# A change to a kernel

A Trainium2 kernel in raw Bass. Each change is traced through the code before it is run; then its result is given, and at the end why.

## The inputs

From the reference program:

~~~python
kernel_name = 'mk_xattn_ffn_d1_seqx_r8_5c5219'
~~~

The reference program's inputs, by name, type and shape:

~~~text
x: float32 [1, 1024, 128]
ctx_1024: float32 [1, 6404, 128]
mask_BxS2_bf1: bool [1, 6404]
L0_xattn_Wq: float32 [128, 1024]
L0_xattn_Wk: float32 [128, 256]
L0_xattn_Wv: float32 [128, 256]
L0_xattn_Wo: float32 [1024, 128]
L0_xattn_rel_pos_bias: float32 [16, 384]
L0_ffn_weight: float32 [128, 128]
L0_ffn_aux_weight1: float32 [128, 128]
L0_ffn_aux_weight2: float32 [128, 128]
L0_ffn_bias: float32 [128]
~~~

## The kernel

This version passes the check below. Parts that the changes do not touch are left out, as marked.

~~~python
from contextlib import ExitStack
import concourse.bass as bass
from concourse import mybir
ALU = mybir.AluOpType
ACT = mybir.ActivationFunctionType
AX = mybir.AxisListType
F32 = mybir.dt.float32
F32R = mybir.dt.float32r
BF16 = mybir.dt.bfloat16
F16 = mybir.dt.float16
I32 = mybir.dt.int32
U8 = mybir.dt.uint8
P = 128
ROWS = 1024
KEYS = 6404
DM = 128
HEADS = 16
GROUPS = 4
REP = HEADS // GROUPS
D = 64
CLIP = 383
ALL_TILES = -(-KEYS // 256) * 2
KEYS_PAD = ALL_TILES * P
PAD_TILES = ALL_TILES - KEYS // P
TILES = -(-KEYS // P)
# ... lines 26 to 28 left out
SPARE_PARTS = 6
assert TILES * P % SPARE_PARTS == 0 and 2 * SPARE_PARTS <= QUERY_ITEMS
ITEM = 2 * P
CTX_PART = 512
CTX_PARTS = KEYS_PAD // CTX_PART
FILL = 4
SLOTS = 3
# ... lines 36 to 43 left out
HALVES = ROWS // UNIT
BLOCKS = UNIT // P
VCOLS = 2 * D + 1
# ... lines 47 to 53 left out
EPS = 1e-5
# ... lines 55 to 61 left out
A_BUFS = 3
# ... lines 63 to 65 left out
STEPS = HALVES * TILES
assert STEPS % S_BUFS == 0 and STEPS % 2 == 0 and P_BUFS % 2 == 0
LEAST = -3.0e38
LAG = 6
# ... lines 70 to 86 left out
assert all(sorted(tiles) == list(range(TILES)) for tiles in TILE_AT)
# ... lines 88 to 93 left out
def seek_order(u):
# ... lines 95 to 105 left out
    assert not near and not far
    return order, at
SEEK = [seek_order(u) for u in range(HALVES)]
ORDER = [order for order, _ in SEEK]
# ... lines 110 to 123 left out
assert all([ORDER[u][i] for i in FAR[u][:BLOCKS]] == [(r, FIRST_PIECE) for r in range(BLOCKS)] for u in range(HALVES))
# ... lines 125 to 127 left out
TABLE = max([t * P + u * UNIT + UNIT for u in range(HALVES) for t in BAND[u]]
            + [ORDER[u][i][1] * PIECE + ORDER[u][i][0] * P + u * UNIT + PIECE for u in range(HALVES) for i in NEAR[u]])
SHIFT = 17
# ... lines 131 to 135 left out
TURN = TILES - SHIFT
assert STEPS % 2 == 0 and TURN % 2 == 0
# ... lines 138 to 140 left out
POOL_STEPS = list(POOL_AT.values())
assert len(set(POOL_STEPS)) == len(POOL_STEPS)
LOW = []
for _s in range(0, STEPS, 2):
    LOW += [(_s, 1), (_s + 1, 1)] if _s in POOL_STEPS else [(_s, 2)]
LOW_DVE = [f for f, n in LOW if f not in POOL_STEPS]
LOW_AT, POOL_AFTER = {}, {}
for _f, _n in LOW:
    if _f not in POOL_STEPS:
# ... lines 150 to 155 stand in the diff
        scr = {"k": nc.dram_tensor("k_scr", [2, GROUPS * D, KEYS_PAD], F16, kind="Internal").ap(),
               "q": nc.dram_tensor("q_scr", [2, HEADS * D, ROWS], F16, kind="Internal").ap(),
               "bias": nc.dram_tensor("bias_scr", [HEADS, TABLE + P], F32, kind="Internal").ap(),
               "v": nc.dram_tensor("v_scr", [GROUPS, P, ALL_TILES * VCOLS], F16, kind="Internal").ap()}
# ... lines 160 to 169 stand in the diff
        self.hilo = ctx.enter_context(nc.sbuf_tensor("k_hilo", [P, kcols], F16))
        self.high = ctx.enter_context(nc.sbuf_tensor("k_high", [P, kcols], F16))
        self.seek = ctx.enter_context(nc.sbuf_tensor("k_seek", [P, kcols], F16))
        self.s_seek = [ctx.enter_context(nc.semaphore(f"a_ks{c}")) for c in range(LOADS)]
        self.s_scores = [ctx.enter_context(nc.semaphore(f"a_k{c}")) for c in range(LOADS)]
    def cols(self, c):
        return slice(c * LOAD, min((c + 1) * LOAD, TILES * P))
    def load_seek(self, sp, scr, g, c):
        sp.dma_start(self.seek[0:D, self.cols(c)], scr["k"][0, bass.ds(g * D, D), self.cols(c)]
                     ).then_inc(self.s_seek[c], 16)
    def load_scores(self, sp, scr, g, c):
        for part, to in enumerate((self.hilo[0:D, self.cols(c)], self.hilo[D:P, self.cols(c)])):
            sp.dma_start(to, scr["k"][part, bass.ds(g * D, D), self.cols(c)]
                         ).then_inc(self.s_scores[c], 16)
        sp.dma_start(self.high[0:D, self.cols(c)], scr["k"][0, bass.ds(g * D, D), self.cols(c)]
                     ).then_inc(self.s_scores[c], 16)
def layer_norm(dve, act, x, xc, sq, st, s_dve, s_act, base_dve, base_act, factor, role):
    mean, var, sd, rs = (st[:, i, :] for i in range(4))
    wide = x.shape
    if role == "act":
        act.wait_ge(s_dve, base_dve + 6)
        act.activation(sd, var, ACT.Sqrt).then_inc(s_act, 1)
        return
    dve.tensor_reduce(mean, x, AX.X, ALU.add).then_inc(s_dve, 1)
    dve.wait_ge(s_dve, base_dve + 1)
    dve.tensor_scalar(mean, mean, -1.0 / DM, None, ALU.mult).then_inc(s_dve, 1)
    dve.wait_ge(s_dve, base_dve + 2)
    dve.tensor_tensor(xc, x, mean.unsqueeze(2).to_broadcast(wide), ALU.add).then_inc(s_dve, 1)
    dve.wait_ge(s_dve, base_dve + 3)
    dve.tensor_tensor(sq, xc, xc, ALU.mult).then_inc(s_dve, 1)
    dve.wait_ge(s_dve, base_dve + 4)
    dve.tensor_reduce(var, sq, AX.X, ALU.add).then_inc(s_dve, 1)
    dve.wait_ge(s_dve, base_dve + 5)
    dve.tensor_scalar(var, var, 1.0 / DM, EPS, ALU.mult, ALU.add).then_inc(s_dve, 1)
    dve.wait_ge(s_act, base_act + 1)
    dve.reciprocal(rs, sd).then_inc(s_dve, 1)
    dve.wait_ge(s_dve, base_dve + 7)
    dve.tensor_scalar(rs, rs, factor, None, ALU.mult).then_inc(s_dve, 1)
    dve.wait_ge(s_dve, base_dve + 8)
    dve.tensor_tensor(xc, xc, rs.unsqueeze(2).to_broadcast(wide), ALU.mult).then_inc(s_dve, 1)
def project(nc, ins, scr, v_scale, keys):
    with ExitStack() as ctx:
        def sb(name, shape, dt):
            return ctx.enter_context(nc.sbuf_tensor(name, shape, dt))
        def sem(name):
            return ctx.enter_context(nc.semaphore(name))
        x = sb("x", [P, ROWS // P, DM], F32)
        xc = sb("xc", [P, ROWS // P, DM], F32)
        sq = sb("sq", [P, ROWS // P, DM], F32)
        st = sb("st", [P, 4, ROWS // P], F32)
        xT = sb("xT", [DM, ROWS], F32)
        ident = sb("ident", [P, P], F32)
        wk = sb("wk", [DM, GROUPS * D], F32)
        wv = sb("wv", [DM, GROUPS * D], F32)
        wq = sb("wq", [DM, HEADS * D], F32)
        cos_q = sb("cos_q", [P, ROWS // P, D], F32)
        sin_q = sb("sin_q", [P, ROWS // P, D], F32)
# ... lines 227 to 231 left out
        ctxT = sb("ctxT", [DM, KEYS_PAD], F32)
# ... lines 233 to 246 left out
        prod = ctx.enter_context(nc.psum_tensor("prod", [P, 2, 512], F32))
        turned = ctx.enter_context(nc.psum_tensor("turned", [P, 2, 512], F32))
        mask_row = sb("mask_row", [P, TILES * P], U8)
        row_const = sb("p_row_const", [P, 3], F32)
        v_ps = ctx.enter_context(nc.psum_tensor("v_ps", [P, 2, 512], F32))
# ... lines 252 to 254 left out
        s_w = sem("p_w")
# ... lines 256 to 259 left out
        s_ln = sem("p_ln")
        s_sqrt = sem("p_sqrt")
# ... lines 262 to 277 left out
        s_out = [sem(f"p_out{i}") for i in range(SLOTS)]
# ... lines 279 to 283 left out
        bias = sb("p_bias", [HEADS, TABLE + P], F32)
# ... lines 285 to 290 left out
        def after(eng, sem_, value):
            if value > 0:
                eng.wait_ge(sem_, value)
# ... lines 294 to 324 left out
        def _(sp):
            def load_context(c):
                cols = slice(c * CTX_PART, (c + 1) * CTX_PART)
                sp.dma_start(ctxT[:, cols], ins["ctxT"][:, cols]).then_inc(s_ctx[c], 16)
            def load_tables(i):
                tiles = TABLE_TILES[i]
                sp.dma_start(cos_k[:, tiles, :], ins["cos_k"][:, tiles, :]).then_inc(s_tab[i], 16)
                sp.dma_start(sin_k[:, tiles, :], ins["sin_k"][:, tiles, :]).then_inc(s_tab[i], 16)
            def store(f, dst, width):
                for part in range(2):
                    src = parts[:, f % SLOTS, part, :].rearrange("p (a n) -> p a n", a=dst(part).shape[1])
                    sp.dma_start(dst(part), src[:, :, 0:width]).then_inc(s_out[f % SLOTS], 16)
            def store_values(i):
                sp.wait_ge(s_vl, 2 * i + 2)
                sp.wait_ge(s_ones, 2 if i == KEY_ITEMS // 2 - 1 else 1)
                cols = slice(i * 4 * VCOLS, (i + 1) * 4 * VCOLS)
# ... lines 341 to 356 left out
            sp.dma_start(x[:, :, :], ins["x"]).then_inc(s_x, 16)
            sp.dma_start(ident[:, :], ins["ident"]).then_inc(s_x, 16)
            sp.dma_start(wk[:, :], ins["wk"]).then_inc(s_w, 16)
            sp.dma_start(wv[:, :], ins["wv"]).then_inc(s_w, 16)
            sp.dma_start(wq[:, :], ins["wq"]).then_inc(s_w, 16)
            sp.dma_start(mask_in[:, :], ins["mask_col"]).then_inc(s_mask, 16)
# ... lines 363 to 369 left out
            sp.dma_start(bias[:, :], ins["bias_ext"]).then_inc(s_bias, 16)
            sp.dma_start(row_const[:, :], ins["row_const"]).then_inc(s_spare, 16)
            sp.dma_start(mask_row[D:P, :], ins["mask_row"][:, 0:TILES * P].to_broadcast([D, TILES * P])
                         ).then_inc(s_spare, 16)
            sp.dma_start(cos_q[:, :, :], ins["cos_q"]).then_inc(s_late, 16)
            sp.dma_start(sin_q[:, :, :], ins["sin_q"]).then_inc(s_late, 16)
            sp.dma_start(valid[:, :], ins["valid"]).then_inc(s_late, 16)
# ... lines 377 to 380 left out
            for slot in range(SLOTS):
                sp.wait_ge(s_out[slot], 32 * len(range(slot, KEY_FILLS, SLOTS)))
            sp.wait_ge(s_rel, 2)
            sp.dma_start(scr["bias"], bias[:, :]).then_inc(s_bout, 16)
            with_values(queries, 0, None, values)
            sp.wait_ge(s_bout, 16)
            for slot in range(SLOTS):
                sp.wait_ge(s_out[slot], 32 * len(range(slot, fill_of(KEY_ITEMS + QUERY_ITEMS - 1) + 1, SLOTS)))
                sp.wait_ge(s_vout[slot], 16 * len(range(slot, KEY_ITEMS // 2, SLOTS)))
        @block.tensor
        def _(pe):
            def project_keys(n):
                pe.wait_ge(s_ctx[n * ITEM // CTX_PART], 16)
                after(pe, s_terms, n - 1)
                for t in range(2):
                    mm = pe.matmul(prod[:, n % 2, t * 256:(t + 1) * 256], ctxT[:, n * ITEM + t * P:n * ITEM + (t + 1) * P],
                                   wk[:, :], start=True, stop=True)
                mm.then_inc(s_proj, 1)
            def transpose_keys(n):
                pe.wait_ge(s_rot, n + 1)
                after(pe, s_lo, n - 1)
                for pair in range(2):
                    for t in range(2):
                        mm = pe.transpose(turned[:, n % 2, (pair * 2 + t) * P:(pair * 2 + t + 1) * P],
                                          rot[:, n % 2, t * 256 + pair * P:t * 256 + (pair + 1) * P],
                                          ident[:, :])
                mm.then_inc(s_turn, 1)
# ... lines 408 to 412 left out
            def transpose_queries(n):
                pe.wait_ge(s_rot, n + 1)
                pe.wait_ge(s_lo, n - 1)
                for pair in range(4):
                    cols = slice(pair * P, (pair + 1) * P)
                    mm = pe.transpose(turned[:, n % 2, cols], rot[:, n % 2, cols], ident[:, :])
                mm.then_inc(s_turn, 1)
            def project_values(v):
# ... lines 421 to 423 left out
                for t in range(2):
                    mm = pe.matmul(v_ps[:, v % 2, t * 256:(t + 1) * 256], ctxT[:, v * ITEM + t * P:v * ITEM + (t + 1) * P],
                                   wv[:, :], start=True, stop=True)
                mm.then_inc(s_v, 1)
            pe.wait_ge(s_w, 48)
# ... lines 429 to 439 left out
            pe.wait_ge(s_ln, 9)
            pe.wait_ge(s_scale, 1)
            for r in range(ROWS // P):
                pe.transpose(x_ps[:, r // 4, r % 4, :], xc[:, r, :], ident[:, :]).then_inc(s_xT, 1)
# ... lines 444 to 446 left out
        def _(dve):
            def terms(n, shape, cos, sin):
# ... lines 449 to 458 left out
                for a, b in ((0, 1), (1, 0)):
                    at = lead + (slice(a * D // 2, (a + 1) * D // 2),)
                    other = lead + (slice(b * D // 2, (b + 1) * D // 2),)
                    mm = dve.tensor_tensor(to[at], src[other], sin[at].to_broadcast(half), ALU.mult)
                mm.then_inc(s_terms, 1)
            def key_terms(n):
                if n * 2 in TABLE_STARTS:
                    dve.wait_ge(s_masked, 2 * TABLE_STARTS.index(n * 2) + 2)
# ... lines 467 to 471 left out
            def low(n):
# ... lines 473 to 475 left out
                dve.scalar_tensor_tensor(out=to[:, 1], in0=turned_of(n), scalar=scale[:, :], in1=to[:, 0],
                                         op0=ALU.mult, op1=ALU.subtract).then_inc(s_lo, 1)
# ... lines 478 to 482 left out
            def scales():
# ... lines 484 to 487 left out
                dve.wait_ge(s_w, 48)
# ... lines 489 to 492 left out
                dve.tensor_reduce(most[:, 3:4], largest[:, :], AX.X, ALU.max).then_inc(s_bnd, 1)
                dve.wait_ge(s_bnd, 4)
                dve.tensor_tensor(weighed[:, 0:1], most[:, 0:1], most[:, 3:4], ALU.mult).then_inc(s_bnd, 1)
                dve.tensor_tensor(weighed[:, 1:2], most[:, 1:2], most[:, 3:4], ALU.mult).then_inc(s_bnd, 1)
                dve.tensor_scalar(weighed[:, 2:3], most[:, 2:3], 1.0, None, ALU.mult).then_inc(s_bnd, 1)
# ... lines 498 to 501 left out
                dve.reciprocal(ratio[:, 0:1], bound[:, 0:1]).then_inc(s_scale, 1)
                dve.wait_ge(s_scale, 2)
                dve.tensor_tensor(ratio[:, 1:2], ratio[:, 0:1], bound[:, 2:3], ALU.mult).then_inc(s_scale, 1)
# ... lines 505 to 511 left out
                dve.reciprocal(ratio[:, 3:4], k_scale[:, :]).then_inc(s_scale, 1)
                dve.wait_ge(s_scale, 6)
                dve.tensor_scalar(q_scale[:, :], ratio[:, 3:4], SCALE, None, ALU.mult).then_inc(s_scale, 1)
# ... lines 515 to 517 left out
                dve.tensor_scalar(power[:, 1:2], power[:, 0:1], 2.0 ** -14, None, ALU.mult).then_inc(s_scale, 1)
                dve.wait_ge(s_scale, 9)
                dve.reciprocal(v_scale[:, :], power[:, 1:2]).then_inc(s_scale, 1)
                dve.wait_ge(s_scale, 10)
                dve.tensor_scalar(wv[:, :], wv[:, :], v_scale[:, :], None, ALU.mult).then_inc(s_wv, 1)
# ... lines 523 to 542 left out
        def _(act):
            def high(n):
# ... lines 545 to 548 left out
                if n % FILL == 0 or n >= KEY_ITEMS and (n - KEY_ITEMS) % FILL == 0:
                    after(act, s_out[f % SLOTS], f // SLOTS * 32)
# ... lines 551 to 559 left out
            def spare_rows(n):
                part = n - KEY_ITEMS
                if part < 2 * SPARE_PARTS:
                    to, cols = (keys.seek, keys.high)[part // SPARE_PARTS], TILES * P // SPARE_PARTS
                    cols = slice(part % SPARE_PARTS * cols, (part % SPARE_PARTS + 1) * cols)
                    act.activation(to[D:P, cols], mask_row[D:P, cols], ACT.Identity, scale=row_const[D:P, 0:1],
                                   bias=row_const[D:P, 1:2])
            def relative_bias():
                act.wait_ge(s_bias, 16)
                act.activation(far[:, :], bias[:, 0:1], ACT.Copy, scale=-SCALE).then_inc(s_rel, 1)
                act.wait_ge(s_rel, 1)
                act.activation(bias[:, :], bias[:, :], ACT.Identity, scale=SCALE, bias=far[:, :]).then_inc(s_rel, 1)
            layer_norm(None, act, x[:, :, :], xc[:, :, :], sq[:, :, :], st, s_ln, s_sqrt, 0, 0, 1.0, "act")
# ... lines 573 to 579 left out
        def _(pool):
            def mask_tables(i):
                tiles = TABLE_TILES[i]
                pool.wait_ge(s_tab[i], 32)
                for tab in (cos_k, sin_k):
                    pool.tensor_tensor(tab[:, tiles, :], tab[:, tiles, :], maskf[:, tiles].unsqueeze(2).to_broadcast(
                        [P, tiles.stop - tiles.start, D]), ALU.mult).then_inc(s_masked, 1)
            def rotate(n):
                pool.wait_ge(s_terms, n + 1)
                after(pool, s_turn, n - 1)
                pool.tensor_tensor(rot[:, n % 2, :], t_cos[:, n % 2, :], t_sin[:, n % 2, :], ALU.add
                                   ).then_inc(s_rot, 1)
            pool.memset(vst[:, :, :, :, ONES], 1.0).then_inc(s_ones, 1)
            pool.wait_ge(s_maskf, 1)
            for n in range(KEY_ITEMS + QUERY_ITEMS):
                for i in MASK_BEFORE.get(n, ()):
                    mask_tables(i)
                rotate(n)
            pool.wait_ge(s_late, 48)
            last = KEY_ITEMS // 2 - 1
            pool.wait_ge(s_vout[last % SLOTS], 16 * (last // SLOTS))
# ... lines 601 to 607 stand in the diff
        def sem(name):
            return ctx.enter_context(nc.semaphore(name))
        k_hilo, k_high, k_seek = keys.hilo, keys.high, keys.seek
        s_ks, s_k = keys.s_seek, keys.s_scores
        values = sb("values", [P, TILES, VCOLS], F16)
        table = sb("table", [P, 2, TABLE], F32)
        q_hihi = sb("q_hihi", [P, HALVES, UNIT], F16)
        q_low = sb("q_low", [P, HALVES, UNIT], F16)
        q_seek = sb("q_seek", [P, HALVES, UNIT], F16)
        prob = sb("prob", [P, P_BUFS, UNIT], F32)
# ... lines 618 to 624 left out
        ident = sb("aident", [P, P], F32)
# ... lines 626 to 630 left out
        s_ps = ctx.enter_context(nc.psum_tensor("s_ps", [P, S_BUFS, 512], F32))
        a_ps = ctx.enter_context(nc.psum_tensor("a_ps", [P, A_BUFS, 512], F32))
        o_ps = ctx.enter_context(nc.psum_tensor("o_ps", [P, 2, 512], F32))
# ... lines 634 to 642 left out
        s_near = sem("a_near")
        s_after = sem("a_after")
        s_row = sem("a_row")
        s_max = sem("a_max")
        s_sc = sem("a_sc")
        s_band = sem("a_band")
        s_exp = sem("a_exp")
        s_lo = sem("a_lo")
        s_plo = sem("a_plo")
# ... lines 652 to 657 stand in the diff
                eng.wait_ge(sem_, value)
        def half_of(s):
            u, place = divmod(s, TILES)
            return u, place, TILE_AT[u][place]
        def ahead(h, s):
            return (h, s + LAG) if s + LAG < STEPS else (h + 1, s + LAG - STEPS)
        def buf(h, s):
            return (h * STEPS + s) % P_BUFS
        def unit(h, u):
            return h * 2 + u
        def read(eng, h, u, i):
            if i in NEAR[u]:
                eng.wait_ge(s_near, h * NEAR_PER_HEAD + u * len(NEAR[0]) + NEAR[u].index(i) + 1)
            else:
                eng.wait_ge(s_copy, h * FAR_PER_HEAD + u * len(FAR[0]) + FAR[u].index(i) + 1)
        def bank(u, i):
# ... lines 674 to 678 left out
        block = ctx.enter_context(nc.Block())
        @block.sync
        def _(sp):
            def load_seek_keys(g, loads, searched=None):
                for c in loads:
                    if searched is not None:
                        sp.wait_ge(s_seek, searched + LOAD_USED[c])
                    keys.load_seek(sp, scr, g, c)
            def load_keys(g, before):
                for c in KEYS_FIRST.values() if before is None else KEYS_ORDER:
                    lo, hi = c * LOAD_TILES, min((c + 1) * LOAD_TILES, TILES)
                    if before is not None:
                        sp.wait_ge(s_sc, before + KEYS_USED[c])
                        keys.load_scores(sp, scr, g, c)
                        sp.wait_ge(s_pv, before + KEYS_USED[c])
                    sp.dma_start(values[:, lo:hi, :],
                                 scr["v"][g, :, lo * VCOLS:hi * VCOLS].rearrange("p (t n) -> p t n", n=VCOLS)
                                 ).then_inc(s_val[c], 16)
            def query(h, part, u):
                return scr["q"][part, bass.ds(h * D, D), u * UNIT:(u + 1) * UNIT]
# ... lines 699 to 707 left out
            def load_table(h, b):
                sp.dma_start(table[:, b, :], sliding(scr["bias"], h)).then_inc(s_tab, 16)
            def load_head(h, new_group):
                sp.wait_ge(s_seek, (h * 2 - 1) * SEEKS)
                load_seek(h, 0)
                sp.wait_ge(s_pv, (h - 1) * STEPS + 1)
# ... lines 714 to 720 left out
                sp.wait_ge(s_sc, h * STEPS - TILES)
                load_query(h, 0)
                if new_group is not None:
                    load_keys(new_group, h * STEPS - TILES)
                sp.wait_ge(s_sc, h * STEPS)
                load_query(h, 1)
            sp.dma_start(row_const[:, :], ins["row_const"]).then_inc(s_c, 16)
            load_seek(0, 0)
            sp.dma_start(ident[:, :], ins["ident"]).then_inc(s_c, 16)
            sp.dma_start(mask_col[:, :], ins["mask_col"]).then_inc(s_c, 16)
            load_table(0, 0)
            load_query(0, 0)
            load_seek(0, 1)
            load_keys(0, None)
# ... lines 735 to 740 stand in the diff
            for j in range(SHIFT):
                seek(0, 0, TILES + j)
                seek(0, 1, j)
        def through_heads(slot):
            for h in range(HEADS):
                for s in range(STEPS):
                    slot(h, s, h + 1 < HEADS or s < TURN)
        def searched(h, s, more):
            x = s + SHIFT
# ... lines 750 to 754 left out
        def _(pe):
            def seek(h, u, j, groups, followed=True):
# ... lines 757 to 759 left out
                for i in SEEK_AT[u].get(j, []):
# ... lines 761 to 769 left out
                    elif i == row_place + 2:
                        pe.wait_ge(s_max, unit(h, u))
# ... lines 772 to 774 left out
                    pe.matmul(a_ps[:, bank(u, i), 0:w], q_seek[:, u, r * P:(r + 1) * P],
                              k_seek[:, c * PIECE:c * PIECE + w], start=True, stop=True).then_inc(s_seek, 1)
                if j == ROW_STEP:
                    pe.wait_ge(s_after, (unit(h, u) + 1) * AFTER_STEPS)
# ... lines 779 to 781 left out
                    for r in range(BLOCKS):
                        mm = pe.matmul(a_ps[:, row_place % A_BUFS, r * P:(r + 1) * P], negmax[:, r, :], ident_h[:, :],
                                       start=True, stop=True)
                    mm.then_inc(s_row, 1)
            def scores(h, s, groups):
                u, place, t = half_of(s)
                if place == 0:
                    pe.wait_ge(s_q[u], (h + 1) * 48)
                    pe.wait_ge(s_max, unit(h, u) + 1)
                if u == 0 and place in KEYS_FIRST:
                    pe.wait_ge(s_k[KEYS_FIRST[place]], groups * 48)
                after(pe, s_exp, h * STEPS + s - S_BUFS + 1)
                cols = slice(t * P, (t + 1) * P)
                pe.matmul(s_ps[:, s % S_BUFS, :], k_hilo[:, cols], q_hihi[:, u, :], start=True, stop=False)
                pe.matmul(s_ps[:, s % S_BUFS, :], k_high[:, cols], q_low[:, u, :], start=False, stop=True
                          ).then_inc(s_sc, 1)
            def products(h, s, groups):
                u, place, t = half_of(s)
                if s in POOL_STEPS:
                    pe.wait_ge(s_plo, h * len(POOL_STEPS) + POOL_STEPS.index(s) + 1)
                elif s in LOW_DVE:
                    pe.wait_ge(s_lo, h * len(LOW_DVE) + LOW_DVE.index(s) + 1)
# ... lines 804 to 807 left out
                for r in range(BLOCKS):
                    rows = slice(r * P, (r + 1) * P)
                    acc = o_ps[:, r // 2, (r % 2) * VCOLS:(r % 2 + 1) * VCOLS]
                    pe.matmul(acc, prob_hi[:, buf(h, s), rows, 1], values[:, t, :],
                              start=(place == 0 and r % 2 == 0), stop=False, skip_group_check=True)
                    mm = pe.matmul(acc[:, D:VCOLS], prob_lo[:, buf(h, s), rows], values[:, t, D:VCOLS],
                                   start=False, stop=(place == TILES - 1), skip_group_check=True)
                mm.then_inc(s_pv, 1)
# ... lines 816 to 828 left out
        def _(act):
            def seek(h, u, j):
                for i in SEEK_AT[u].get(j, []):
# ... lines 832 to 834 left out
                    act.wait_ge(s_seek, unit(h, u) * SEEKS + i + 1)
# ... lines 836 to 845 left out
                    act.activation(to, a_ps[:, bank(u, i), 0:w], ACT.Copy).then_inc(s_copy, 1)
                if j == ROW_STEP + 1:
                    act.wait_ge(s_row, unit(h, u) + 1)
                    act.activation(q_low[D:P, u, :], a_ps[D:P, ROW_PLACE[1 - u] % A_BUFS, :], ACT.Copy).then_inc(s_max, 1)
            def exponentials(h, s):
                u, place, t = half_of(s)
                if IN_BAND[u][place]:
                    act.wait_ge(s_band, h * BAND_PER_HEAD + BAND_STEPS.index(s) + 1)
                else:
                    act.wait_ge(s_sc, h * STEPS + s + 1)
# ... lines 856 to 858 left out
            def take_sums(h, u):
                act.wait_ge(s_pv, h * STEPS + (u + 1) * TILES)
                act.wait_ge(s_osum, unit(h, u) * 2 + 1)
# ... lines 862 to 876 left out
        def _(dve):
            def bias_of(h, first, w):
                return table[:, bass.ds(h % 2, 1), first:first + w].rearrange("p o n -> p (o n)")
            def take_near(h, u, i):
# ... lines 881 to 885 left out
                dve.wait_ge(s_seek, unit(h, u) * SEEKS + i + 1)
# ... lines 887 to 889 left out
            def take_best(h, u, i):
# ... lines 891 to 896 left out
                rows = [ORDER[u][piece][0] for piece in pieces]
                rows = slice(rows[0], rows[-1] + 1, max(rows[-1] - rows[0], 1))
                done = joins_before(h, u) + k
                read(dve, h, u, i)
                after(dve, s_best, done)
                dve.tensor_tensor(best[:, u, rows, 0:w], best[:, u, rows, 0:w], seen[:, done % SEEN_BUFS, 0:len(pieces), 0:w],
                                  ALU.max).then_inc(s_best, 1)
            def after_search(h, u, j):
                n = unit(h, u) * AFTER_STEPS
# ... lines 906 to 915 left out
                if j == TILES + JOIN_LAG:
# ... lines 917 to 919 left out
                    dve.tensor_reduce(near_top[:, u, :, FIRST_PIECE], best[:, u, :, 0:PIECE >> FOLDS], AX.X, ALU.max
                                      ).then_inc(s_after, 1)
                if j == TILES + JOIN_LAG + 1:
                    dve.wait_ge(s_near, h * NEAR_PER_HEAD + (u * len(NEAR[0])) + len(NEAR[u]))
                    dve.wait_ge(s_after, n + FOLDS + 1)
                    dve.tensor_reduce(top[:, 0, :], near_top[:, u, :, :], AX.X, ALU.max).then_inc(s_after, 1)
                    dve.wait_ge(s_after, n + FOLDS + 2)
                    after(dve, s_row, unit(h, u))
                    dve.tensor_scalar(negmax[:, :, ROW_NEGMAX_HI], top[:, 0, :], -PEN, -1.0 / TOP_HI, ALU.max, ALU.mult
                                      ).then_inc(s_after, 1)
                    dve.tensor_scalar(top[:, 1, :], top[:, 0, :], -PEN, -1.0 / TOP_LO, ALU.max, ALU.mult
                                      ).then_inc(s_after, 1)
                    dve.wait_ge(s_after, n + FOLDS + 4)
                    dve.scalar_tensor_tensor(out=negmax[:, :, ROW_NEGMAX_LO], in0=negmax[:, :, ROW_NEGMAX_HI],
                                             scalar=-TOP_HI / TOP_LO, in1=top[:, 1, :],
                                             op0=ALU.mult, op1=ALU.add).then_inc(s_after, 1)
# ... lines 936 to 947 left out
            def near_bias(h, s):
                u, place, t = half_of(s)
                if IN_BAND[u][place]:
                    if s == BAND_STEPS[0]:
                        dve.wait_ge(s_tab, (h + 1) * 16)
                    dve.wait_ge(s_sc, h * STEPS + s + 1)
                    dve.scalar_tensor_tensor(
                        out=s_ps[:, s % S_BUFS, :], in0=bias_of(h, t * P + u * UNIT, UNIT),
                        scalar=keep[:, t:t + 1], in1=s_ps[:, s % S_BUFS, :], op0=ALU.mult, op1=ALU.add
                    ).then_inc(s_band, 1)
            def low_parts(h, x):
                for first in LOW_AT.get(x, []):
                    n = 1 if first + 1 in LOW_DVE or first - 1 in POOL_STEPS else 2
                    bufs = slice(buf(h, first), buf(h, first) + n)
                    dve.wait_ge(s_exp, h * STEPS + first + n)
# ... lines 963 to 968 stand in the diff
                for search in searched(h, s, more):
                    seek_near(*search)
                if within:
                    h2, x = ahead(h, s)
                    if x == 0:
                        low_parts(h2 - 1, STEPS)
                    low_parts(h2, x)
                elif s + LAG == STEPS:
                    low_parts(h, STEPS)
# ... lines 978 to 982 left out
            dve.tensor_copy(ident_h[:, :], ident[:, :]).then_inc(s_set, 1)
            dve.tensor_copy(keep[:, :], mask_col[:, 0:TILES]).then_inc(s_set, 1)
            dve.wait_ge(s_set, 4)
            dve.tensor_scalar(q_seek[D:P, :, :], prob[D:P, 0:HALVES, :], row_const[D:P, 2:3], None, ALU.add
# ... lines 987 to 989 left out
            dve.tensor_scalar(negmax[:, :, ROW_PEN], prob[:, 0, 0:BLOCKS], ROOT_PEN, None, ALU.add).then_inc(s_set, 1)
            dve.wait_ge(s_set, 7)
            first_search(seek)
            for s in range(LAG):
# ... lines 994 to 997 left out
        def _(pool):
            def take_output(h, u):
                pool.wait_ge(s_o, unit(h, u) + 1)
                blocks = slice(u * BLOCKS, (u + 1) * BLOCKS)
                pool.tensor_tensor(attn[:, blocks, bass.ds(h * D, D)], o_sb[:, u, :, 0:D], o_sb[:, u, :, D:2 * D],
                                   ALU.add).then_inc(s_osum, 1)
                pool.tensor_tensor(den[:, blocks, bass.ds(h, 1)], o_sb[:, u, :, ONES:ONES + 1],
                                   v_scale[:, :].unsqueeze(1).to_broadcast([P, BLOCKS, 1]), ALU.mult
                                   ).then_inc(s_osum, 1)
            def low_part(h, s):
                if s in POOL_AT:
                    s = POOL_AT[s]
                    before = POOL_AFTER[s]
                    after(pool, s_lo, h * len(LOW_DVE) + (0 if before is None else LOW_DVE.index(before) + 1))
                    pool.wait_ge(s_exp, h * STEPS + s + 1)
                    pool.tensor_tensor(prob_lo[:, buf(h, s), :], prob[:, buf(h, s), :],
                                       prob_hi[:, buf(h, s), :, 1], ALU.subtract).then_inc(s_plo, 1)
            def slot(h, s, more):
                if s + LAG < STEPS or more:
# ... lines 1017 to 1022 stand in the diff
            for s in range(LAG):
# ... lines 1024 to 1030 stand in the diff
        def sem(name):
# ... lines 1032 to 1097 stand in the diff
                        for q in range(4):
# ... lines 1099 to 1181 stand in the diff
def kernel(x, ctx_1024, mask_BxS2_bf1, L0_xattn_Wq, L0_xattn_Wk, L0_xattn_Wv, L0_xattn_Wo,
           L0_xattn_rel_pos_bias, L0_ffn_weight, L0_ffn_aux_weight1, L0_ffn_aux_weight2, L0_ffn_bias):
    import numpy as np
    import concourse.bacc as bacc
    from concourse.bass_utils import run_bass_kernel_spmd
    f32 = np.float32
    xr = np.asarray(x)[0, ::-1].reshape(ROWS // P, P, DM).transpose(1, 0, 2)
    ctxT = np.zeros((DM, KEYS_PAD), f32)
    ctxT[:, :KEYS] = np.asarray(ctx_1024)[0].T
    mask = np.zeros((KEYS_PAD,), bool)
    mask[:KEYS] = np.asarray(mask_BxS2_bf1)[0]
    mask_col = mask.reshape(-1, P).T
    expo = (np.arange(0, D, 2, dtype=f32) / f32(D)).astype(np.float64)
    inv = (f32(1) / (10000.0 ** expo).astype(f32)).astype(f32)
    inv = np.repeat(inv, 2)[None, :]
    sign = np.where(np.arange(D) < D // 2, -1.0, 1.0).astype(f32)
    def rotary(fn, positions):
        angle = (inv * positions.astype(f32)[:, None]).astype(np.float64)
        return fn(angle).astype(f32).reshape(-1, P, D).transpose(1, 0, 2)
    ext = np.abs(np.arange(TABLE + P) - (ROWS - 1)).clip(0, CLIP)
    bias_ext = np.asarray(L0_xattn_rel_pos_bias)[:, ext]
    row_const = np.zeros((P, 3), f32)
    row_const[ROW_PEN, 0], row_const[ROW_PEN, 1] = ROOT_PEN, -ROOT_PEN
    row_const[[ROW_NEGMAX_HI, ROW_NEGMAX_LO], 1] = TOP_HI, TOP_LO
    row_const[ROW_PEN, 2] = ROOT_PEN
    arrays = {
# ... lines 1208 to 1215 stand in the diff
        "valid": (np.arange(KEYS_PAD).reshape(-1, P).T[:, -PAD_TILES:] < KEYS).astype(f32),
        "ident": np.eye(P, dtype=f32), "row_const": row_const,
    }
    arrays = {"in_" + k: np.ascontiguousarray(v) for k, v in arrays.items()}
    nc = bacc.Bacc("TRN2", target_bir_lowering=False, num_devices=1)
    aps = {k[3:]: nc.dram_tensor(k, v.shape, mybir.dt.from_np(v.dtype), kind="ExternalInput").ap()
           for k, v in arrays.items()}
    aps["out"] = nc.dram_tensor("out", (P, ROWS // P, DM), F32, kind="ExternalOutput").ap()
    build(nc, aps)
    got = run_bass_kernel_spmd(nc, [arrays], core_ids=[0]).results[0]["out"]
    return np.ascontiguousarray(got.transpose(1, 0, 2).reshape(ROWS, DM)[::-1])[None]
~~~

## The check

Each version is built for the chip and then run in the instruction-level simulator with its race detector on. The run must end, and the outputs must be finite and agree with the reference within bounds. A version can fail by a data race, a semaphore race, a deadlock, NaN or inf, wrong values, a read of memory that it has not written, or a refusal by the build. The simulator fills memory that was never written with NaN and refuses most reads of bytes that still belong to an earlier tile.

## Change 1, to the kernel above

~~~diff
--- before.py
+++ after.py
@@ -150,6 +150,8 @@
         LOW_AT.setdefault(_f + _n, []).append(_f)
 for _s, _f in POOL_AT.items():
     POOL_AFTER[_f] = max((f for f, n in LOW if f not in POOL_STEPS and f + n < _s), default=None)
+NORMALISE_AT = [TURN + 8 + 8 * e for e in range(HEADS // 2 - 1)]
+assert NORMALISE_AT[-1] < STEPS - LAG
 def attention(nc, ins, out):
     outer = ExitStack()
     with outer:
@@ -160,10 +162,11 @@
         v_scale = outer.enter_context(nc.sbuf_tensor("v_scale", [P, 1], F32))
         keys = Keys(nc, outer)
         project(nc, ins, scr, v_scale, keys)
+        ending = Ending(nc, outer)
         attn = outer.enter_context(nc.sbuf_tensor("attn", [P, ROWS // P, HEADS * D], F32))
         den = outer.enter_context(nc.sbuf_tensor("den", [P, ROWS // P, HEADS], F32))
-        attend(nc, ins, scr, v_scale, keys, attn, den)
-        finish(nc, ins, attn, den, out)
+        attend(nc, ins, scr, v_scale, keys, ending, attn, den)
+        finish(nc, ending, attn, den, out)
 class Keys:
     def __init__(self, nc, ctx):
         kcols = TILES * P
@@ -601,7 +604,7 @@
             for g in range(GROUPS):
                 mm = pool.tensor_copy(vst[:, last % SLOTS, g, 4 - PAD_TILES:4, ONES], valid[:, :])
             mm.then_inc(s_ones, 1)
-def attend(nc, ins, scr, v_scale, keys, attn, den):
+def attend(nc, ins, scr, v_scale, keys, ending, attn, den):
     with ExitStack() as ctx:
         def sb(name, shape, dt):
             return ctx.enter_context(nc.sbuf_tensor(name, shape, dt))
@@ -652,6 +655,8 @@
         s_pv = sem("a_pv")
         s_o = sem("a_o")
         s_osum = sem("a_osum")
+        s_recip = sem("a_recip")
+        s_norm = sem("a_norm")
         prob_hi = prob[:, :, :].bitcast(BF16).rearrange("p s (n two) -> p s n two", two=2)
         def after(eng, sem_, value):
             if value > 0:
@@ -735,6 +740,7 @@
             load_query(0, 1)
             for h in range(1, HEADS):
                 load_head(h, h // REP if h % REP == 0 else None)
+            ending.load(sp, ins)
         def first_search(seek):
             for j in range(TILES):
                 seek(0, 0, j)
@@ -963,6 +969,9 @@
                     dve.tensor_tensor(prob_lo[:, bufs, :], prob[:, bufs, :], prob_hi[:, bufs, :, 1],
                                       ALU.subtract).then_inc(s_lo, 1)
             def slot(h, s, more):
+                if h == HEADS - 1 and s == TURN + 4:
+                    dve.wait_ge(s_osum, unit(h - 1, 0) * 2 + 1)
+                    dve.reciprocal(den[:, :, 0:HEADS - 2], den[:, :, 0:HEADS - 2]).then_inc(s_recip, 1)
                 within = s + LAG < STEPS or more
                 if within:
                     near_bias(*ahead(h, s))
@@ -1017,6 +1026,9 @@
                     low_part(*ahead(h, s))
                 if s == TILES + 3:
                     take_output(h, 0)
+                if h == HEADS - 1 and s in NORMALISE_AT:
+                    pool.wait_ge(s_recip, 1)
+                    normalise(pool, attn, den, NORMALISE_AT.index(s), s_norm)
                 if s == 3 and h > 0:
                     take_output(h - 1, 1)
             pool.memset(den[:, :, :], 0.0).then_inc(s_osum, 1)
@@ -1024,7 +1036,27 @@
                 low_part(0, s)
             through_heads(slot)
             take_output(HEADS - 1, 1)
-def finish(nc, ins, attn, den, out):
+class Ending:
+    def __init__(self, nc, ctx):
+        def sb(name, shape):
+            return ctx.enter_context(nc.sbuf_tensor(name, shape, F32))
+        self.x = sb("fx", [P, ROWS // P, DM])
+        self.ident = sb("fident", [P, P])
+        self.wo = sb("wo", [P, HEADS * D // P, DM])
+        self.w = sb("w", [DM, 3, DM])
+        self.bias = sb("bias", [P, DM])
+        self.s_in = ctx.enter_context(nc.semaphore("f_in"))
+    def load(self, sp, ins):
+        sp.dma_start(self.ident[:, :], ins["ident"]).then_inc(self.s_in, 16)
+        sp.dma_start(self.wo[:, :, :], ins["wo"]).then_inc(self.s_in, 16)
+        sp.dma_start(self.w[:, :, :], ins["w"]).then_inc(self.s_in, 16)
+        sp.dma_start(self.x[:, :, :], ins["x"]).then_inc(self.s_in, 16)
+        sp.dma_start(self.bias[:, :], ins["bias"].to_broadcast([P, DM])).then_inc(self.s_in, 16)
+def normalise(eng, attn, den, e, done):
+    cols = attn[:, :, e * P:(e + 1) * P].rearrange("p r (h n) -> p r h n", h=2)
+    eng.tensor_tensor(cols, cols, den[:, :, 2 * e:2 * e + 2].unsqueeze(3).to_broadcast([P, ROWS // P, 2, D]),
+                      ALU.mult).then_inc(done, 1)
+def finish(nc, ending, attn, den, out):
     with ExitStack() as ctx:
         def sb(name, shape, dt):
             return ctx.enter_context(nc.sbuf_tensor(name, shape, dt))
@@ -1032,66 +1064,64 @@
             return ctx.enter_context(nc.semaphore(name))
         NB = ROWS // P
         NE = HEADS * D // P
-        x = sb("fx", [P, NB, DM], F32)
+        x, ident, wo, w, bias, s_in = ending.x, ending.ident, ending.wo, ending.w, ending.bias, ending.s_in
         x1 = sb("x1", [P, NB, DM], F32)
         xc = sb("fxc", [P, NB, DM], F32)
         sq = sb("fsq", [P, NB, DM], F32)
         st = sb("fst", [P, 4, NB], F32)
         res = sb("res", [P, NB, DM], F32)
-        ident = sb("fident", [P, P], F32)
-        wo = sb("wo", [P, NE, DM], F32)
-        w = sb("w", [DM, 3, DM], F32)
-        bias = sb("bias", [DM, 1], F32)
         attnT = sb("attnT", [P, 2, ROWS], F32)
-        hT = sb("hT", [DM, 5, ROWS], F32)
+        hT = sb("hT", [DM, ROWS], F32)
+        y = sb("fy", [P, NB, DM], F32)
+        w_tail = sb("w_tail", [DM, DM], F32)
+        w_all = sb("w_all", [DM, DM], F32)
         tr = ctx.enter_context(nc.psum_tensor("tr", [P, 4, 512], F32))
         acc = ctx.enter_context(nc.psum_tensor("acc", [P, 2, 512], F32))
-        s_in = sem("f_in")
+        w_ps = ctx.enter_context(nc.psum_tensor("w_ps", [P, 2, P], F32))
         s_den = sem("f_den")
         s_norm = sem("f_norm")
-        s_norm2 = sem("f_norm2")
         s_tr = sem("f_tr")
         s_ev = sem("f_ev")
         s_ev2 = sem("f_ev2")
         s_acc = sem("f_acc")
-        s_t = sem("f_t")
+        s_w = sem("f_w")
+        s_wc = sem("f_wc")
+        s_x1 = sem("f_x1")
+        s_ln = sem("f_ln")
+        s_xc = sem("f_xc")
+        s_sq = sem("f_sq")
+        s_sqrt = sem("f_sqrt")
+        s_hT = sem("f_hT")
+        s_z = sem("f_z")
+        s_pre = sem("f_pre")
         s_y = sem("f_y")
-        s_mm = sem("f_mm")
-        s_ln = sem("f_ln")
-        s_sqrt = sem("f_sqrt")
-        s_x1 = sem("f_x1")
         s_res = sem("f_res")
         s_out = sem("f_out")
+        mean, var, sd, rs = (st[:, i, :] for i in range(4))
+        def rows(half):
+            return slice(half * 4, half * 4 + 4)
+        def blocks(bank):
+            return bank.rearrange("p (q n) -> p q n", n=P)
         block = ctx.enter_context(nc.Block())
-        def tr_bank(i):
-            return tr[:, i % 4, :]
-        def normalise(eng, e, done):
-            cols = attn[:, :, e * P:(e + 1) * P].rearrange("p r (h n) -> p r h n", h=2)
-            eng.tensor_tensor(cols, cols, den[:, :, 2 * e:2 * e + 2].unsqueeze(3).to_broadcast([P, NB, 2, D]),
-                              ALU.mult).then_inc(done, 1)
         @block.gpsimd
         def _(pool):
-            pool.wait_ge(s_den, 1)
-            for e in range(1, NE, 2):
-                normalise(pool, e, s_norm2)
+            for half in range(2):
+                pool.wait_ge(s_xc, half + 1)
+                pool.tensor_tensor(sq[:, rows(half), :], xc[:, rows(half), :], xc[:, rows(half), :], ALU.mult
+                                   ).then_inc(s_sq, 1)
         @block.sync
         def _(sp):
-            sp.dma_start(ident[:, :], ins["ident"]).then_inc(s_in, 16)
-            sp.dma_start(wo[:, :, :], ins["wo"]).then_inc(s_in, 16)
-            sp.dma_start(x[:, :, :], ins["x"]).then_inc(s_in, 16)
-            sp.dma_start(w[:, :, :], ins["w"]).then_inc(s_in, 16)
-            sp.dma_start(bias[:, :], ins["bias"]).then_inc(s_in, 16)
             for half in range(2):
                 sp.wait_ge(s_res, half + 1)
-                sp.dma_start(out[:, half * 4:(half + 1) * 4, :], res[:, half * 4:(half + 1) * 4, :]
-                             ).then_inc(s_out, 16)
+                sp.dma_start(out[:, rows(half), :], res[:, rows(half), :]).then_inc(s_out, 16)
             sp.wait_ge(s_out, 32)
         @block.tensor
         def _(pe):
             pe.wait_ge(s_in, 80)
             for e in range(NE + 1):
                 if e < NE:
-                    pe.wait_ge((s_norm, s_norm2)[e % 2], e // 2 + 1)
+                    if e == NE - 1:
+                        pe.wait_ge(s_norm, 1)
                     for half in range(2):
                         if e >= 2:
                             pe.wait_ge(s_ev if half == 0 else s_ev2, e - 1)
@@ -1099,83 +1129,95 @@
                             mm = pe.transpose(tr[:, (2 * e + half) % 4, q * P:(q + 1) * P],
                                               attn[:, half * 4 + q, e * P:(e + 1) * P], ident[:, :])
                         mm.then_inc(s_tr, 1)
+                if e == 0:
+                    pe.matmul(w_ps[:, 0, :], w[:, 1, :], w[:, 2, :], start=True, stop=True).then_inc(s_w, 1)
+                if e == 2:
+                    pe.wait_ge(s_wc, 1)
+                    pe.matmul(w_ps[:, 1, :], w[:, 0, :], w_tail[:, :], start=True, stop=True).then_inc(s_w, 1)
                 if e >= 1:
                     pe.wait_ge(s_ev, e)
                     pe.wait_ge(s_ev2, e)
                     for half in range(2):
-                        mm = pe.matmul(acc[:, half, :], wo[:, e - 1, :],
-                                       attnT[:, (e - 1) % 2, half * 512:(half + 1) * 512],
-                                       start=(e == 1), stop=(e == NE))
-                    mm.then_inc(s_acc, 1)
+                        for q in range(4):
+                            mm = pe.matmul(acc[:, half, q * P:(q + 1) * P],
+                                           attnT[:, (e - 1) % 2, (half * 4 + q) * P:(half * 4 + q + 1) * P],
+                                           wo[:, e - 1, :], start=(e == 1 and q == 0), stop=(e == NE),
+                                           skip_group_check=True)
+                        mm.then_inc(s_acc, 1)
             for half in range(2):
-                pe.wait_ge(s_t, half + 1)
+                pe.wait_ge(s_xc, half + 1)
                 for q in range(4):
-                    mm = pe.transpose(tr[:, half, q * P:(q + 1) * P],
-                                      hT[:, 0, (half * 4 + q) * P:(half * 4 + q + 1) * P], ident[:, :])
+                    mm = pe.transpose(tr[:, half, q * P:(q + 1) * P], xc[:, half * 4 + q, :], ident[:, :])
                 mm.then_inc(s_tr, 1)
-            pe.wait_ge(s_ln, 9)
+            pe.wait_ge(s_wc, 2)
             for half in range(2):
+                pe.wait_ge(s_hT, half + 1)
                 for q in range(4):
-                    mm = pe.transpose(tr[:, 2 + half, q * P:(q + 1) * P], xc[:, half * 4 + q, :], ident[:, :])
-                mm.then_inc(s_tr, 1)
-            for i in range(3):
-                for half in range(2):
-                    pe.wait_ge(s_t, 2 + 2 * i + half + 1)
-                    pe.matmul(acc[:, half, :], w[:, i, :], hT[:, 1 + i, half * 512:(half + 1) * 512],
-                              start=True, stop=True).then_inc(s_mm, 1)
-            for half in range(2):
-                pe.wait_ge(s_y, half + 1)
-                for q in range(4):
-                    mm = pe.transpose(tr[:, half, q * P:(q + 1) * P],
-                                      hT[:, 4, (half * 4 + q) * P:(half * 4 + q + 1) * P], ident[:, :])
-                mm.then_inc(s_tr, 1)
+                    mm = pe.matmul(tr[:, 2 + half, q * P:(q + 1) * P],
+                                   hT[:, (half * 4 + q) * P:(half * 4 + q + 1) * P], w_all[:, :],
+                                   start=True, stop=True)
+                mm.then_inc(s_z, 1)
         @block.vector
         def _(dve):
-            dve.reciprocal(den[:, :, :], den[:, :, :]).then_inc(s_den, 1)
+            dve.reciprocal(den[:, :, HEADS - 2:HEADS], den[:, :, HEADS - 2:HEADS]).then_inc(s_den, 1)
             dve.wait_ge(s_den, 1)
-            normalise(dve, 0, s_norm)
-            dve.wait_ge(s_in, 80)
+            normalise(dve, attn, den, NE - 1, s_norm)
             for e in range(NE):
-                if e % 2 == 0 and e + 2 < NE:
-                    normalise(dve, e + 2, s_norm)
                 dve.wait_ge(s_tr, 2 * e + 1)
                 if e >= 2:
-                    dve.wait_ge(s_acc, e - 1)
+                    dve.wait_ge(s_acc, 2 * (e - 1))
                 dve.tensor_copy(attnT[:, e % 2, 0:512], tr[:, (2 * e) % 4, :]).then_inc(s_ev, 1)
+            dve.wait_ge(s_in, 80)
             for half in range(2):
-                dve.wait_ge(s_acc, NE)
-                dve.tensor_copy(hT[:, 0, half * 512:(half + 1) * 512], acc[:, half, :]).then_inc(s_t, 1)
+                dve.wait_ge(s_acc, 2 * (NE - 1) + half + 1)
+                dve.tensor_tensor(x1[:, rows(half), :], blocks(acc[:, half, :]), x[:, rows(half), :], ALU.add
+                                  ).then_inc(s_x1, 1)
+                dve.wait_ge(s_x1, half + 1)
+                dve.tensor_reduce(mean[:, rows(half)], x1[:, rows(half), :], AX.X, ALU.add).then_inc(s_ln, 1)
+            dve.wait_ge(s_ln, 2)
+            dve.tensor_scalar(mean, mean, -1.0 / DM, None, ALU.mult).then_inc(s_ln, 1)
+            dve.wait_ge(s_ln, 3)
             for half in range(2):
-                dve.wait_ge(s_tr, 2 * NE + half + 1)
-                rows = slice(half * 4, half * 4 + 4)
-                dve.tensor_tensor(x1[:, rows, :], tr[:, half, :].rearrange("p (q n) -> p q n", q=4), x[:, rows, :],
-                                  ALU.add).then_inc(s_x1, 1)
-            dve.wait_ge(s_x1, 2)
-            layer_norm(dve, None, x1[:, :, :], xc[:, :, :], sq[:, :, :], st, s_ln, s_sqrt, 0, 0, 1.0, "dve")
+                dve.tensor_tensor(xc[:, rows(half), :], x1[:, rows(half), :],
+                                  mean[:, rows(half)].unsqueeze(2).to_broadcast([P, 4, DM]), ALU.add).then_inc(s_xc, 1)
+            dve.wait_ge(s_tr, 2 * NE + 1)
+            dve.tensor_copy(hT[:, 0:512], tr[:, 0, :]).then_inc(s_hT, 1)
             for half in range(2):
-                dve.wait_ge(s_tr, 2 * NE + 2 + half + 1)
-                dve.tensor_copy(hT[:, 1, half * 512:(half + 1) * 512], tr[:, 2 + half, :]).then_inc(s_t, 1)
-            for i in range(2):
-                for half in range(2):
-                    dve.wait_ge(s_mm, 2 * i + half + 1)
-                    dve.tensor_copy(hT[:, 2 + i, half * 512:(half + 1) * 512], acc[:, half, :]).then_inc(s_t, 1)
+                dve.wait_ge(s_sq, half + 1)
+                dve.tensor_reduce(var[:, rows(half)], sq[:, rows(half), :], AX.X, ALU.add).then_inc(s_ln, 1)
+            dve.wait_ge(s_ln, 5)
+            dve.tensor_scalar(var, var, 1.0 / DM, EPS, ALU.mult, ALU.add).then_inc(s_ln, 1)
+            dve.wait_ge(s_sqrt, 1)
+            dve.reciprocal(rs, sd).then_inc(s_ln, 1)
+            dve.wait_ge(s_ln, 7)
             for half in range(2):
-                dve.wait_ge(s_tr, 2 * NE + 4 + half + 1)
-                rows = slice(half * 4, half * 4 + 4)
-                dve.tensor_tensor(res[:, rows, :], tr[:, half, :].rearrange("p (q n) -> p q n", q=4),
-                                  x1[:, rows, :], ALU.add).then_inc(s_res, 1)
+                dve.wait_ge(s_z, half + 1)
+                for q in range(4):
+                    r = half * 4 + q
+                    mm = dve.scalar_tensor_tensor(out=y[:, r, :], in0=tr[:, 2 + half, q * P:(q + 1) * P],
+                                                  scalar=st[:, 3, r:r + 1], in1=bias[:, :], op0=ALU.mult, op1=ALU.add)
+                mm.then_inc(s_pre, 1)
+            for half in range(2):
+                dve.wait_ge(s_y, half + 1)
+                dve.tensor_tensor(res[:, rows(half), :], y[:, rows(half), :], x1[:, rows(half), :], ALU.add
+                                  ).then_inc(s_res, 1)
         @block.scalar
         def _(act):
             for e in range(NE):
                 act.wait_ge(s_tr, 2 * e + 2)
                 if e >= 2:
-                    act.wait_ge(s_acc, e - 1)
+                    act.wait_ge(s_acc, 2 * (e - 1))
                 act.copy(attnT[:, e % 2, 512:1024], tr[:, (2 * e + 1) % 4, :]).then_inc(s_ev2, 1)
-            layer_norm(None, act, x1[:, :, :], xc[:, :, :], sq[:, :, :], st, s_ln, s_sqrt, 0, 0, 1.0, "act")
+                if e in (0, 2):
+                    act.wait_ge(s_w, e // 2 + 1)
+                    act.copy((w_tail, w_all)[e // 2][:, :], w_ps[:, e // 2, :]).then_inc(s_wc, 1)
+            act.wait_ge(s_tr, 2 * NE + 2)
+            act.copy(hT[:, 512:1024], tr[:, 1, :]).then_inc(s_hT, 1)
+            act.wait_ge(s_ln, 6)
+            act.activation(sd, var, ACT.Sqrt).then_inc(s_sqrt, 1)
             for half in range(2):
-                act.wait_ge(s_mm, 4 + half + 1)
-                act.activation(hT[:, 4, half * 512:(half + 1) * 512], acc[:, half, :], ACT.Tanh,
-                               bias=bias[:, 0:1]).then_inc(s_y, 1)
+                act.wait_ge(s_pre, half + 1)
+                act.activation(y[:, rows(half), :], y[:, rows(half), :], ACT.Tanh).then_inc(s_y, 1)
 def build(nc, aps):
     ins = dict(aps)
     attention(nc, ins, aps["out"])
@@ -1208,8 +1250,9 @@
         "x": xr, "ctxT": ctxT, "mask_row": mask[None, :], "mask_col": mask_col,
         "wq": np.asarray(L0_xattn_Wq), "wk": np.asarray(L0_xattn_Wk), "wv": np.asarray(L0_xattn_Wv),
         "wo": np.asarray(L0_xattn_Wo).reshape(-1, P, DM).transpose(1, 0, 2),
-        "w": np.stack([np.asarray(a) for a in (L0_ffn_weight, L0_ffn_aux_weight1, L0_ffn_aux_weight2)], axis=1),
-        "bias": np.asarray(L0_ffn_bias)[:, None],
+        "w": np.stack([np.asarray(L0_ffn_weight).T, np.asarray(L0_ffn_aux_weight1).T, np.asarray(L0_ffn_aux_weight2)],
+                      axis=1),
+        "bias": np.asarray(L0_ffn_bias)[None, :],
         "bias_ext": bias_ext,
         "cos_k": rotary(np.cos, np.arange(KEYS_PAD)), "sin_k": sign * rotary(np.sin, np.arange(KEYS_PAD)),
         "cos_q": rotary(np.cos, np.arange(ROWS)[::-1]), "sin_q": sign * rotary(np.sin, np.arange(ROWS)[::-1]),
~~~

### Trace

1. Hunks in order.
- `NORMALISE_AT` and its assert are new constants.
- `Ending(nc, outer)` is built after `project`, and passed to `attend` and `finish`.
- `attend` gains `s_recip` and `s_norm`, `ending.load` at the end of the sync stream, a DVE reciprocal of `den[:, :, 0:HEADS - 2]`, and Pool `normalise` calls.
- `Ending` holds `fx`, `fident`, `wo`, `w`, `bias` [P, DM] and `f_in`. `normalise` becomes a module function.
- `finish` is rewritten: `hT` is [DM, ROWS]; `y`, `w_tail`, `w_all` and the PSUM tensor `w_ps` are new. The semaphores `s_w, s_wc, s_xc, s_sq, s_hT, s_z, s_pre` are new. `acc` now has rows on partitions, and the three FFN matrices are folded into one.
- The host transposes the first two FFN matrices and gives the bias as [1, DM].

2. Numbers: TILES = 51, STEPS = 102, SHIFT = 17, TURN = 34. `NORMALISE_AT` is 42, 50, ..., 90, seven entries, and 90 < 96 holds.

3. Is `den` complete for heads 0..13 at the early reciprocal? DVE waits `s_osum` for `unit(14, 0) * 2 + 1` = 57. Pool increments it once for the memset and twice per unit: 28 units give 57, so heads 0 to 13 are finished. Head 14 writes columns 14 and head 15 writes 15, outside 0:14. Pool reaches that value at h=14, s=3, well before DVE's h=15, s=38, so the wait does not depend on anything later.

4. Are the Pool normalisations ordered? `pool.wait_ge(s_recip, 1)` follows the reciprocal, which itself follows value 57, so the earlier `attn` writes have completed too. e = 0..6 covers heads 0..13 exactly once. Later `take_output(15, 0)` at s=54 touches head 15 only. Nobody waits on `a_norm`, and PE reads those columns in `finish`, after the end of the attend block. `den` from the last `take_output` crosses the same boundary to DVE, so what the block exit orders covers both.

5. Memory of `Ending`: 4096 + 512 + 4096 + 1536 + 512 = 10752 bytes per partition, now live through `attend`. Several attend buffers and constants are left out, so the total cannot be formed. PSUM in `finish`: tr 4 banks, acc 2, w_ps 1 KiB, seven banks of eight.

6. Loads: five DMAs of 16 give 80 on `f_in`. PE waits 80 before its first transpose, DVE waits 80 before reading `x` and so before `bias`. ACT and Pool read none of these buffers. The bias source is a step-0 broadcast of a DRAM row, and a source may repeat.

7. Folding algebra. `w[:, 1, :]` holds W1 transposed, so the first matmul gives W1·W2 in `w_tail`; `w[:, 0, :]` holds W0 transposed, so the second gives W0·W1·W2. PE waits `s_wc` 1 before reading `w_tail` and overwriting in the same bank as `w_ps[:, 0, :]`, so the ACT read is over. ACT waits `s_w` 1 at e=0 and 2 at e=2; the PE matmuls stand before any wait that needs those ACT steps. No cycle.

8. Transpose and evacuation loop. At e=2 PE waits `s_ev` 1 and `s_ev2` 1, so banks 0 and 1 are empty. DVE at e=2 waits `s_acc` 2: the loop trip e=1 increments twice, after both halves read `attnT[:, 0]`. At e=7 it waits 12, which is the trip for e=6. The last trip brings 16. For e = 7, `s_norm` 1 orders DVE's normalise of heads 14 and 15, itself behind `s_den` 1.

9. Accumulation in `acc`: `start=(e == 1 and q == 0)`. The Trainium skill's PSUM page says the first matmul clears the whole bank's bits over the written quadrants, and later ones overwrite where the bit is clear. So q = 1..3 at e=1 overwrite, and e = 2..8 add. The groups use disjoint columns. This is sound.

10. `x1`: DVE waits `s_acc` 15, then 16. At 15 PE may still write bank 1 while DVE reads bank 0; the banks differ. The mean chain runs `s_x1` 1, `s_ln` 1, `s_x1` 2, `s_ln` 2, then 3 after the scaling, then `s_xc` 1 and 2. Each read has its wait.

11. Second transposes: PE waits `s_xc`, writes tr banks 0 and 1, last used at e=6 and evacuated since `s_ev` and `s_ev2` reached 8. `s_tr` goes to 17, then 18.

12. Who fills `hT`? DVE: `dve.wait_ge(s_tr, 2 * NE + 1)` then `dve.tensor_copy(hT[:, 0:512], tr[:, 0, :]).then_inc(s_hT, 1)`. ACT: `act.wait_ge(s_tr, 2 * NE + 2)` then `act.copy(hT[:, 512:1024], tr[:, 1, :]).then_inc(s_hT, 1)`. Both engines increment the same semaphore. PE does `pe.wait_ge(s_hT, half + 1)`: value 1 is meant to mean that columns 0:512 are in place. Is DVE's increment forced to be first?

13. ACT's copy needs `s_tr` 18 only. That value needs PE's second group of transposes, which needs `s_xc` 2, a DVE instruction standing before DVE's `hT` copy. Nothing makes ACT, or the PE transposes, wait for the DVE copy itself. So DVE could still be copying bank 0 when ACT finishes bank 1 and takes `s_hT` to 1. PE then passes the wait for half 0 and reads `hT[:, 0:512]`, with DVE's write unordered. PE's other wait there, `s_wc` 2, concerns only the weights. The wait for 1 can be met by either increment. The wait for 2 is sound.

14. Do other semaphores have two sources? `s_ev` is DVE only, `s_ev2` ACT only, `s_wc` ACT, `s_sq` Pool, `s_ln` DVE, `s_tr`, `s_acc`, `s_w` and `s_z` PE. `s_in` is awaited only at its full 80. Only `s_hT` is shared between engines and awaited at an intermediate value.

15. The tail: `sq` after `s_xc`; `var` after `s_sq`, giving `s_ln` 4 and 5, then 6; ACT waits 6 for the square root; the reciprocal brings 7. The z matmuls write banks 2 and 3, drained at e=7. `scalar_tensor_tensor` takes one PSUM input, `in1` from SBUF, and scalar `st[:, 3, r:r + 1]`, the reciprocal deviation of row r. (xc·W)·rs + bias equals the old value before tanh. `s_pre`, `s_y` and `s_res` close the chain.

16. Weighing: values and waits agree elsewhere, and no cycle was found. SBUF room cannot be totalled. The standing fault is PE's `s_hT` wait for 1, met by DVE's or ACT's increment, with unordered `hT` bytes behind it. It holds by structure, whichever copy happens to finish first. The forecast is a report of a semaphore race; a data race on `hT` is the same fault under another name.

Verdict before the run: it fails with a semaphore race (chance of passing: 6 in 100).

### Result

The version failed with a semaphore race.

~~~text
SemaphoreRace: PE (I-40004) waits for semaphore $212 f_hT >= 1, which can be met by DVE (I-40055) (incremented it to 1) and also by Activation (I-40108) (incremented it to 2): on hardware the wait may pass after either.
~~~

## Trying a fix

Step 13 found this fault. The message's wait is PE's `f_hT >= 1` for half 0; DVE's copy takes the count to 1 and Activation's takes it to 2, in an order nothing forces. Each half needs a count with one source.

~~~diff
--- before.py
+++ after.py
@@ -1093,4 +1093,5 @@
         s_sqrt = sem("f_sqrt")
         s_hT = sem("f_hT")
+        s_hT2 = sem("f_hT2")
         s_z = sem("f_z")
         s_pre = sem("f_pre")
@@ -1152,5 +1153,5 @@
             pe.wait_ge(s_wc, 2)
             for half in range(2):
-                pe.wait_ge(s_hT, half + 1)
+                pe.wait_ge((s_hT, s_hT2)[half], 1)
                 for q in range(4):
                     mm = pe.matmul(tr[:, 2 + half, q * P:(q + 1) * P],
@@ -1213,5 +1214,5 @@
                     act.copy((w_tail, w_all)[e // 2][:, :], w_ps[:, e // 2, :]).then_inc(s_wc, 1)
             act.wait_ge(s_tr, 2 * NE + 2)
-            act.copy(hT[:, 512:1024], tr[:, 1, :]).then_inc(s_hT, 1)
+            act.copy(hT[:, 512:1024], tr[:, 1, :]).then_inc(s_hT2, 1)
             act.wait_ge(s_ln, 6)
             act.activation(sd, var, ACT.Sqrt).then_inc(s_sqrt, 1)
~~~

`s_hT` is now raised by DVE alone and `s_hT2` by ACT alone, so each PE wait for 1 names the copy whose columns it reads. No wait is added, and the two copies need from PE only `s_tr` 17 and 18 and earlier counts, which PE raises before these waits, so no cycle can form. One more semaphore is used, and 212 leaves room below 256. The remaining risk is a second fault hidden by the first, such as a data race or wrong values after the folding; the other printed chains have single sources. Chance of passing: 88 in 100.

The patched version passed the check.

The pass confirms that two counts remove the reported race; the patched version was not run on a chip. The patch cures the fault and gives up no overlap, only one more semaphore. "Each half needs a count with one source" is too strong: an `act.wait_ge(s_hT, 1)` before ACT's copy would also do, with more order. "the other printed chains have single sources" is false of `s_in`: five DMAs raise it, safely, since it is awaited at 80.

## Why change 1 failed

The rule comes from the message: unordered increments must not each be able to meet one wait. An increment that the wait does not count is safe when it is ordered after the wait or after the counted increments. Before the change DVE alone raised `s_t` for every `hT` copy that it made, and ACT's writes to `hT`, the tanh outputs, had their own `s_y`.

On a chip the early pass would let PE multiply `hT[:, 0:512]` before DVE's copy has landed. That hazard is real by the code; how often it strikes was not run.

The trace in hindsight. The forecast was right, by the true cause. Steps 12 and 13 decided it, and step 14 narrowed it to one semaphore.

Step 7 is false where it says "the PE matmuls stand before any wait that needs those ACT steps". The second matmul stands behind `pe.wait_ge(s_wc, 1)`, which needs ACT's copy at e=0. There is still no cycle, since ACT reaches that copy with only `s_tr` 2 and `s_w` 1, both of which PE raises at e=0.

Step 5 left SBUF room open because of left-out lines. The simulator's message shows that the build accepted it, and the patched version keeps the same allocations.

To carry over. When a change splits the filling of one buffer between two engines, check whether both increment one semaphore that a consumer awaits at an intermediate value. The wait is safe if each increment that it does not count is ordered after the wait or after the increments that it counts. Otherwise add that order, wait for the full count, or give each part its own semaphore.
